# A change to a kernel

A Trainium2 kernel in raw Bass. Each change is traced through the code before it is run; then its result is given, and at the end why.

## The inputs

From the reference program:

~~~python
kernel_name = 'mk_dlrm_tower_d1_rec_r8_7f5029'
~~~

The reference program's inputs, by name, type and shape:

~~~text
dense_ctx: float32 [512, 16]
ids: int32 [512, 39]
tbl_0: float32 [125000, 32]
tbl_1: float32 [1000, 32]
tbl_2: float32 [1250, 32]
tbl_3: float32 [1000, 32]
tbl_4: float32 [1250, 32]
tbl_5: float32 [1250, 32]
tbl_6: float32 [12500, 32]
tbl_7: float32 [1250, 32]
tbl_8: float32 [1250, 32]
tbl_9: float32 [125000, 32]
tbl_10: float32 [1250, 32]
tbl_11: float32 [12500, 32]
tbl_12: float32 [1250, 32]
tbl_13: float32 [12500, 32]
tbl_14: float32 [12500, 32]
tbl_15: float32 [125000, 32]
tbl_16: float32 [1250, 32]
tbl_17: float32 [1000, 32]
tbl_18: float32 [125000, 32]
tbl_19: float32 [125000, 32]
tbl_20: float32 [1250, 32]
tbl_21: float32 [1250, 32]
tbl_22: float32 [12500, 32]
tbl_23: float32 [1250, 32]
tbl_24: float32 [1000, 32]
tbl_25: float32 [12500, 32]
tbl_26: float32 [1000, 32]
tbl_27: float32 [12500, 32]
tbl_28: float32 [1000, 32]
tbl_29: float32 [125000, 32]
tbl_30: float32 [1000, 32]
tbl_31: float32 [12500, 32]
tbl_32: float32 [1250, 32]
tbl_33: float32 [1250, 32]
tbl_34: float32 [1000, 32]
tbl_35: float32 [1250, 32]
tbl_36: float32 [12500, 32]
tbl_37: float32 [12500, 32]
tbl_38: float32 [1000, 32]
W_top1: float32 [757, 512]
b_top1: float32 [512]
W_top2: float32 [512, 256]
b_top2: float32 [256]
W_top3: float32 [256, 1]
L0_rec_w: float32 [32, 741, 32]
~~~

## The kernel

This version passes the check below.

~~~python
import concourse.bass as bass
from concourse import mybir
from contextlib import ExitStack
F = 39
D = 32
B = 512
P = 128
BT = B // P
Q = P // D
NBLK = (F + Q - 1) // Q
ROWS = [125000, 1000, 1250, 1000, 1250, 1250, 12500, 1250, 1250, 125000, 1250, 12500, 1250, 12500, 12500, 125000, 1250,
        1000, 125000, 125000, 1250, 1250, 12500, 1250, 1000, 12500, 1000, 12500, 1000, 125000, 1000, 12500, 1250, 1250,
        1000, 1250, 12500, 12500, 1000]
KH = 125
NHOT = 2
HOT = sorted(range(F), key=lambda f: ROWS[f])[:Q * NHOT]
ORDER = HOT + [f for f in range(F) if f not in HOT]
J = [max(ROWS[ORDER[Q * n + q]] for q in range(Q)) // KH for n in range(NHOT)]
JMAX = max(J)
NPAIR = F * (F - 1) // 2
DENSE = 16
H1, H2 = 512, 256
def pair_index(i, j):
    return i * F - i * (i + 1) // 2 + (j - i - 1)
def plan():
    chunks = []
    for f in range(F):
        n = f // Q
        cross = [(m, [(f, tuple(range(Q)))]) for m in range(n)]
        for m in range(0, n - 1, 2):
            chunks.append((f, cross[m:m + 2]))
        if n % 2:
            if f % 2:
                chunks.append((f, [(n - 1, [(f - 1, tuple(range(Q)))]), cross[n - 1]]))
            elif f == F - 1:
                chunks.append((f, [cross[n - 1], (n, [(Q * n + 1, (0,)), (Q * n + 2, (1,)), (Q * n, (2,))])]))
        if f % Q == Q - 1:
            a = Q * n
            chunks.append((f, [(n, [(a + 1, (0, 2, 3))]), (n, [(a + 2, (0,)), (a, (3,)), (a + 3, (2,))])]))
    return chunks
CHUNKS = plan()
TILES = [t for _, tiles in CHUNKS for t in tiles]
PARTS = [(m, f, qs) for m, parts in TILES for f, qs in parts]
NT, NW = len(TILES), len(PARTS)
FIRST_TILE = [sum(len(t) for _, t in CHUNKS[:k]) for k in range(len(CHUNKS) + 1)]
FIRST_PART = [sum(len(p) for _, t in CHUNKS[:k] for _, p in t) for k in range(len(CHUNKS) + 1)]
PIECE = 16
NPIECE = (NW + PIECE - 1) // PIECE
WC = PIECE * P // Q
ROWS_T = P // Q
KT = (NT + ROWS_T - 1) // ROWS_T
NBATCH = (NT + Q - 1) // Q
TBUF, WRING, EHL, NAT = 3, 3, 3, 3
PRODS = 5
FLUSH = (2, 4, 5)
def z_row(t, q):
    return t // ROWS_T, D * (t % Q) + Q * ((t % ROWS_T) // Q) + q
def batch_of(t):
    return t // Q
def last_chunk_of(batch):
    last = min(Q * batch + Q, NT) - 1
    return next(k for k in range(len(CHUNKS)) if FIRST_TILE[k + 1] > last)
def steps():
    out = [("table", 0)]
    piece = 0
    for n in range(NHOT):
        stacks = [("feature", Q * (n - 1) + q) for q in range(Q)] if n else []
        for j in range(J[n]):
            if stacks and j % 2 == 0:
                out.append(stacks.pop(0))
            out.append(("slice", n, j))
            if n + 1 < NHOT and j == 3:
                out.append(("table", n + 1))
            if j % W_SLICES == W_SLICES - 1:
                out.append(("weights", piece))
                piece += 1
        out += stacks + [("picked", n)]
    layer1 = [(done, (use, m)) for use, done in enumerate(FLUSH) for m in range(H1 // P)]
    next_layer1 = 0
    first_use = [next((k for k, c in enumerate(CHUNKS) if any(g == f for _, p in c[1] for g, _ in p)), len(CHUNKS))
                 for f in range(F)]
    need = [min(first_use[f:]) for f in range(F)]
    split, stack = Q * NHOT, Q * (NHOT - 1)
    def stacked():
        nonlocal stack
        out.append(("feature", stack))
        stack += 1
        if stack > Q * NHOT and (stack % Q == 0 or stack == F):
            out.append(("block", (stack - 1) // Q))
    for k in range(len(CHUNKS)):
        while split < F and need[split] <= k + AHEAD_SPLIT:
            if split - stack >= EHL - 1:
                stacked()
            else:
                out.append(("split", split))
                split += 1
        while stack < F and need[stack] <= k + AHEAD_STACK:
            stacked()
        if piece < NPIECE and k % W_CHUNKS == 0:
            out.append(("weights", piece))
            piece += 1
        out.append(("chunk", k))
        if layer1 and k >= max(last_chunk_of(layer1[0][0] * ROWS_T // Q - 1) + 5, next_layer1):
            out.append(("layer1", *layer1.pop(0)[1]))
            next_layer1 = k + LAYER1_GAP
    for _, unit in layer1:
        out.append(("layer1", *unit))
    return out
LAYER1_GAP = 2
W_SLICES = 4
TOP_AT = 30
W_CHUNKS = 2
WBUF = 2
AHEAD_SPLIT = 5
AHEAD_STACK = 2
STEPS = steps()
SPARE = [s for s in STEPS if s[0] in ("feature", "block", "layer1")]
USE = {s: n for n, s in enumerate(SPARE)}
def tower(nc, dense_t, ids_t, tables, hot_ids, hot_rows, pick_c, w_dense, w1_z, w1_dense, b1_t, w2_t, b2_t, w3_t, ident_c, select_c, out):
    fp32 = mybir.dt.float32
    fp32r = mybir.dt.float32r
    bf16 = mybir.dt.bfloat16
    fp16 = mybir.dt.float16
    int32 = mybir.dt.int32
    ALU = mybir.AluOpType
    ACT = mybir.ActivationFunctionType
    w_split = nc.dram_tensor("w_split", (NPIECE, 2, P, WC), fp32, kind="Internal").ap()
    ctx = ExitStack()
    with ctx:
        def sb(name, shape, dt=fp32):
            return ctx.enter_context(nc.sbuf_tensor(name, shape, dt))
        def sem(name):
            return ctx.enter_context(nc.semaphore(name))
        ids = sb("ids_sb", [P, (F - Q * NHOT) * BT], mybir.dt.int32)
        e_nat = sb("e_nat", [P, NAT, BT, Q, D])
        e_parts = sb("e_parts", [P, EHL, BT, 2, 2, D], fp32r)
        e_stack_hot = sb("e_stack_hot", [P, Q * NHOT, B], fp32r)
        e_blk = sb("e_blk", [P, NBLK, B])
        w_raw = sb("w_raw", [P, WBUF, WC])
        w_parts = sb("w_parts", [P, WBUF, 2, WC], fp32r)
        w_ring = sb("w_ring", [P, WRING, PIECE, P], fp32r)
        prod = sb("prod", [P, PRODS, 2, B])
        z = sb("z", [P, KT, B])
        w1 = sb("w1", [P, KT, H1])
        w1d = sb("w1d", [DENSE, H1])
        dense = sb("dense", [DENSE, B])
        w2 = sb("w2", [P, H1 // P, H2])
        w3 = sb("w3", [P, H2 // P])
        b1 = sb("b1", [P, H1 // P])
        b2 = sb("b2", [P, H2 // P])
        h1 = sb("h1", [P, H1 // P, B])
        h2 = prod[:, 0]
        y = prod[0:1, 1, 0, :]
        ident = sb("ident", [P, P])
        select = sb("select", [P, 2 * D - Q])
        ident_r = sb("ident_r", [P, P], fp32r)
        with ExitStack() as early:
            def early_sb(name, shape, dt):
                return early.enter_context(nc.sbuf_tensor(name, shape, dt))
            table = early_sb("table", [KH, NHOT, Q, JMAX, D], fp32)
            table_parts = early_sb("table_parts", [KH, 2, 3, Q, JMAX, D], bf16)
            hot_ids_16 = early_sb("hot_ids_16", [KH, 2, Q * B], fp16)
            row_of = early_sb("row_of", [KH, NHOT * JMAX], fp32)
            pick_in = early_sb("pick_in", [P, 2, P], fp32)
            pick = early_sb("pick", [P, 2, P], fp32r)
            e_high_t = early_sb("e_high_t", [P, B], fp32r)
            e_low_t = early_sb("e_low_t", [P, B], fp32r)
        e_stack_late = sb("e_stack_late", [P, F - Q * NHOT, B], fp32r)
        hot_ids_in = [a[0:KH, 0:Q, :].rearrange("p a b -> p (a b)").bitcast(int32) for a in (h1, w1)]
        onehot = z[0:KH].rearrange("p a b -> p (a b)").bitcast(bf16).rearrange("p (a b) -> p a b", a=KT // 2)
        def e_stack(f):
            return e_stack_hot[:, f, :] if f < Q * NHOT else e_stack_late[:, f - Q * NHOT, :]
        t_ps = [ctx.enter_context(nc.psum_tensor(f"t_ps{i}", [P, 2, B], fp32)) for i in range(TBUF)]
        z_ps = ctx.enter_context(nc.psum_tensor("z_ps", [P, B], fp32))
        spare = ctx.enter_context(nc.psum_tensor("spare", [P, B], fp32))
        h1_ps = [t_ps[m // 2][:, m % 2, :] for m in range(H1 // P)]
        h2_ps = [t_ps[2][:, m, :] for m in range(H2 // P)]
        y_ps = z_ps[0:1, :]
        ids_in = sem("ids_in")
        row_of_in = sem("row_of_in")
        consts_in = sem("consts_in")
        top_in = sem("top_in")
        table_in = [sem(f"table_in{n}") for n in range(NHOT)]
        hot_ids_arrived = [sem(f"hot_ids_arrived{n}") for n in range(2)]
        pick_ready = sem("pick_ready")
        table_high = sem("table_high")
        table_rest = sem("table_rest")
        table_mid = sem("table_mid")
        table_low = sem("table_low")
        hot_ids_ready = sem("hot_ids_ready")
        onehot_ready = sem("onehot_ready")
        onehot_used = sem("onehot_used")
        picked_out = sem("picked_out")
        hot_high = sem("hot_high")
        hot_low = sem("hot_low")
        gathered = [sem(f"gathered{f}") for f in range(F)]
        pad_zeroed = sem("pad_zeroed")
        e_high = sem("e_high")
        e_low = sem("e_low")
        spare_filled = sem("spare_filled")
        spare_out = sem("spare_out")
        w_raw_in = [sem(f"w_raw_in{i}") for i in range(WBUF)]
        w_high = sem("w_high")
        w_low = sem("w_low")
        w_saved = [sem(f"w_saved{i}") for i in range(WBUF)]
        w_loaded = [sem(f"w_loaded{i}") for i in range(WRING)]
        t_ready = sem("t_ready")
        prod_ready = sem("prod_ready")
        summed = sem("summed")
        z_out = sem("z_out")
        h1_sum = sem("h1_sum")
        h1_added = sem("h1_added")
        h1_ready = sem("h1_ready")
        h2_sum = sem("h2_sum")
        h2_ready = sem("h2_ready")
        y_sum = sem("y_sum")
        y_ready = sem("y_ready")
        y_stored = sem("y_stored")
        def rows_twice(f):
            rows = e_nat[:, f // Q % NAT, :, f % Q, :]
            return bass.AP(rows.tensor, rows.offset, [rows.ap[0], rows.ap[1], [0, 2], rows.ap[2]])
        block = ctx.enter_context(nc.Block())
        @block.gpsimd
        def _(pool):
            nc.gpsimd.memset(e_blk[P - D:P, NBLK - 1, :], 0.0).then_inc(pad_zeroed, 1)
            pool.wait_ge(ids_in, 16)
            def gather(f):
                if f % Q == 0 and f // Q >= NAT + NHOT:
                    pool.wait_ge(spare_filled, USE["block", f // Q - NAT] + 1)
                for bt in range(BT):
                    at = (f - Q * NHOT) * BT + bt
                    pool.indirect_dma_start(
                        out=e_nat[:, f // Q % NAT, bt, f % Q, :], out_offset=None, in_=tables[ORDER[f]],
                        in_offset=bass.IndirectOffsetOnAxis(ap=ids[:, at:at + 1], axis=0),
                    ).then_inc(gathered[f], 16)
            for f in range(Q * NHOT, F):
                gather(f)
        @block.sync
        def _(sp):
            def raw(i):
                sp.dma_start(w_raw[:, i % WBUF, :], w_dense[i]).then_inc(w_raw_in[i % WBUF], 16)
            def load(i):
                sp.wait_ge(w_saved[i % WBUF], 16 * (i // WBUF + 1))
                if i >= WRING:
                    last = PIECE * (i - WRING + 1)
                    sp.wait_ge(t_ready, next(k for k in range(len(CHUNKS)) if FIRST_PART[k + 1] >= last) + 1)
                for s in range(2):
                    piece = w_split[i, s]
                    twice = bass.AP(piece.tensor, piece.offset, [[0, 2], [Q * WC, D], [1, Q * WC]])
                    sp.dma_start(w_ring[2 * D * s:2 * D * (s + 1), i % WRING].bitcast(fp32).rearrange("p a b -> p (a b)"),
                                 twice).then_inc(w_loaded[i % WRING], 16)
            def hot(n):
                for q in range(Q):
                    rows = tables[ORDER[Q * n + q]].rearrange("(p j) x -> p j x", p=KH)
                    sp.dma_start(table[:, n, q, 0:rows.shape[1], :], rows).then_inc(table_in[n], 16)
                every = hot_ids[n]
                every = bass.AP(every.tensor, every.offset, [[0, KH], [1, Q * B]])
                sp.dma_start(hot_ids_in[n % 2], every).then_inc(hot_ids_arrived[n % 2], 16)
            sp.dma_start(ids[:], ids_t).then_inc(ids_in, 16)
            hot(0)
            sp.dma_start(row_of[:], hot_rows).then_inc(row_of_in, 16)
            hot(1)
            sp.dma_start(pick_in[:], pick_c).then_inc(consts_in, 16)
            raw(0)
            sp.dma_start(ident[:], ident_c).then_inc(consts_in, 16)
            sp.dma_start(select[:], select_c).then_inc(consts_in, 16)
            raw(1)
            loaded = 0
            for step in STEPS:
                if step[0] == "weights":
                    i = step[1]
                    sp.wait_ge(w_high, i + 1)
                    sp.wait_ge(w_low, i + 1)
                    sp.dma_start(w_split[i].rearrange("s p x -> p s x"),
                                 w_parts[:, i % WBUF].bitcast(fp32)).then_inc(w_saved[i % WBUF], 16)
                    if i + WBUF < NPIECE:
                        raw(i + WBUF)
                    if loaded < min(i, WRING):
                        load(loaded)
                        loaded += 1
                elif step[0] == "chunk":
                    if WRING <= loaded < NPIECE and FIRST_PART[step[1]] >= PIECE * (loaded - WRING + 1):
                        load(loaded)
                        loaded += 1
                    if step[1] == TOP_AT:
                        sp.wait_ge(hot_ids_ready, NHOT)
                        for tile, source in ((w1, w1_z), (w1d, w1_dense), (dense, dense_t), (w2, w2_t), (w3, w3_t),
                                             (b1, b1_t), (b2, b2_t)):
                            sp.dma_start(tile[:], source).then_inc(top_in, 16)
            sp.wait_ge(y_ready, 1)
            sp.dma_start(out.rearrange("b o -> o b"), y).then_inc(y_stored, 16)
            sp.wait_ge(y_stored, 16)
        @block.scalar
        def _(act):
            z_taken = 0
            top_waited = False
            def take_z():
                nonlocal z_taken
                last = min(ROWS_T // Q * (z_taken + 1), NBATCH)
                act.wait_ge(summed, last)
                nc.scalar.copy(z[:, z_taken, :], z_ps[:]).then_inc(z_out, 1)
                z_taken += 1
            for step in STEPS:
                if step[0] == "weights":
                    i = step[1]
                    act.wait_ge(w_raw_in[i % WBUF], 16 * (i // WBUF + 1))
                    if i >= WBUF:
                        act.wait_ge(w_saved[i % WBUF], 16 * (i // WBUF))
                    nc.scalar.copy(w_parts[:, i % WBUF, 0, :], w_raw[:, i % WBUF, :]).then_inc(w_high, 1)
                elif step[0] == "split":
                    f = step[1]
                    act.wait_ge(gathered[f], 16 * BT)
                    if f >= Q * NHOT + EHL:
                        act.wait_ge(spare_filled, USE["feature", f - EHL] + 1)
                    nc.scalar.copy(e_parts[:, f % EHL, :, :, 0, :], rows_twice(f)).then_inc(e_high, 1)
                elif step[0] == "feature":
                    f = step[1]
                    act.wait_ge(spare_filled, USE[step] + 1)
                    nc.scalar.copy(e_stack(f), spare[:]).then_inc(spare_out, 1)
                elif step[0] == "table":
                    n = step[1]
                    act.wait_ge(table_in[n], 16 * Q)
                    if n >= 2:
                        act.wait_ge(onehot_used, sum(J[:n - 1]))
                    part = [table_parts[:, n % 2, i, :, 0:J[n], :] for i in range(3)]
                    nc.scalar.copy(part[0], table[:, n, :, 0:J[n], :]).then_inc(table_high, 1)
                    act.wait_ge(table_rest, n + 1)
                    nc.scalar.copy(part[1], table[:, n, :, 0:J[n], :]).then_inc(table_mid, 1)
                elif step[0] == "picked":
                    n = step[1]
                    act.wait_ge(onehot_used, sum(J[:n + 1]))
                    nc.scalar.copy(e_blk[:, n, :], z_ps[:]).then_inc(picked_out, 1)
                    act.wait_ge(picked_out, n + 1)
                    if n:
                        act.wait_ge(spare_filled, USE["feature", Q * n - 1] + 1)
                    nc.scalar.copy(e_high_t[:], e_blk[:, n, :]).then_inc(hot_high, 1)
                elif step[0] == "block":
                    n = step[1]
                    rows = min(F - Q * n, Q) * D
                    act.wait_ge(spare_filled, USE[step] + 1)
                    nc.scalar.copy(e_blk[0:rows, n, :], spare[0:rows, :]).then_inc(spare_out, 1)
                elif step[0] == "layer1" and step[1] == 0:
                    m = step[2]
                    if not top_waited:
                        act.wait_ge(top_in, 16 * 7)
                        top_waited = True
                    act.wait_ge(spare_filled, USE[step] + 1)
                    nc.scalar.activation(h1[:, m, :], spare[:], ACT.Identity, bias=b1[:, m:m + 1]).then_inc(spare_out, 1)
                elif step[0] == "chunk":
                    if z_taken < KT - 1 and step[1] >= last_chunk_of(ROWS_T // Q * (z_taken + 1) - 1) + 3:
                        take_z()
            while z_taken < KT:
                take_z()
            for m in range(H1 // P):
                act.wait_ge(h1_added, m + 1)
                nc.scalar.activation(h1[:, m, :], h1[:, m, :], ACT.Relu).then_inc(h1_ready, 1)
            for m in range(H2 // P):
                act.wait_ge(h2_sum, m + 1)
                nc.scalar.activation(h2[:, m, :], h2_ps[m], ACT.Relu, bias=b2[:, m:m + 1]).then_inc(h2_ready, 1)
            act.wait_ge(y_sum, 1)
            nc.scalar.copy(y, y_ps).then_inc(y_ready, 1)
        @block.vector
        def _(dve):
            dve.wait_ge(pad_zeroed, 1)
            for step in STEPS:
                if step[0] == "table":
                    n = step[1]
                    dve.wait_ge(hot_ids_arrived[n % 2], 16 * (n // 2 + 1))
                    nc.vector.tensor_copy(hot_ids_16[:, n % 2, :], hot_ids_in[n % 2]).then_inc(hot_ids_ready, 1)
                    part = [table_parts[:, n % 2, i, :, 0:J[n], :] for i in range(3)]
                    rest = table[:, n, :, 0:J[n], :]
                    dve.wait_ge(table_high, n + 1)
                    nc.vector.tensor_tensor(rest, rest, part[0], ALU.subtract).then_inc(table_rest, 1)
                    dve.wait_ge(table_mid, n + 1)
                    nc.vector.tensor_tensor(part[2], rest, part[1], ALU.subtract).then_inc(table_low, 1)
                elif step[0] == "slice":
                    n, j = step[1:]
                    if (n, j) == (0, 0):
                        dve.wait_ge(row_of_in, 16)
                    dve.wait_ge(hot_ids_ready, n + 1)
                    at = sum(J[:n]) + j
                    if at >= KT // 2:
                        dve.wait_ge(onehot_used, at - KT // 2 + 1)
                    nc.vector.tensor_scalar(onehot[:, at % (KT // 2), :], hot_ids_16[:, n % 2, :],
                                            row_of[:, n * JMAX + j:n * JMAX + j + 1], None,
                                            ALU.is_equal).then_inc(onehot_ready, 1)
                elif step[0] == "picked":
                    n = step[1]
                    if n == 0:
                        dve.wait_ge(consts_in, 16 * 3)
                        nc.vector.tensor_copy(ident_r[:], ident[:])
                        nc.vector.tensor_copy(pick[:], pick_in[:]).then_inc(pick_ready, 1)
                    dve.wait_ge(hot_high, n + 1)
                    nc.vector.tensor_tensor(e_low_t[:], e_blk[:, n, :], e_high_t[:].bitcast(fp32),
                                            ALU.subtract).then_inc(hot_low, 1)
                elif step[0] == "weights":
                    i = step[1]
                    dve.wait_ge(w_high, i + 1)
                    nc.vector.tensor_tensor(w_parts[:, i % WBUF, 1, :], w_raw[:, i % WBUF, :],
                                            w_parts[:, i % WBUF, 0, :].bitcast(fp32), ALU.subtract).then_inc(w_low, 1)
                elif step[0] == "split":
                    f = step[1]
                    dve.wait_ge(e_high, f - Q * NHOT + 1)
                    nc.vector.tensor_tensor(e_parts[:, f % EHL, :, :, 1, :], rows_twice(f),
                                            e_parts[:, f % EHL, :, :, 0, :].bitcast(fp32), ALU.subtract).then_inc(e_low, 1)
                elif step[0] == "chunk":
                    k = step[1]
                    tiles = CHUNKS[k][1]
                    first, n = tiles[0][0], len(tiles)
                    by = e_blk[:, first:first + 2, :]
                    if tiles[-1][0] == first:
                        by = e_blk[:, first:first + 1, :].to_broadcast([P, n, B])
                    dve.wait_ge(t_ready, k + 1)
                    if tiles[-1][0] < NHOT:
                        dve.wait_ge(picked_out, tiles[-1][0] + 1)
                    else:
                        dve.wait_ge(spare_out, USE["block", tiles[-1][0]] + 1)
                    if k >= PRODS:
                        dve.wait_ge(summed, batch_of(FIRST_TILE[k - PRODS + 1] - 1) + 1)
                    nc.vector.tensor_tensor(prod[:, k % PRODS, 0:n, :], t_ps[k % TBUF][:, 0:n, :], by,
                                            ALU.mult).then_inc(prod_ready, 1)
                elif step[0] == "layer1" and step[1] > 0:
                    m = step[2]
                    dve.wait_ge(spare_filled, USE[step] + 1)
                    nc.vector.tensor_tensor(h1[:, m, :], spare[:], h1[:, m, :], ALU.add).then_inc(spare_out, 1)
            for m in range(H1 // P):
                dve.wait_ge(h1_sum, m + 1)
                nc.vector.tensor_tensor(h1[:, m, :], h1_ps[m], h1[:, m, :], ALU.add).then_inc(h1_added, 1)
        @block.tensor
        def _(pe):
            batches = 0
            def sums(upto):
                nonlocal batches
                while batches < NBATCH and last_chunk_of(batches) < upto:
                    b = batches
                    pe.wait_ge(prod_ready, last_chunk_of(b) + 1)
                    per = ROWS_T // Q
                    if b == 0:
                        pe.wait_ge(picked_out, NHOT)
                    elif b % per == 0:
                        pe.wait_ge(z_out, b // per)
                    for t in range(Q * b, min(Q * b + Q, NT)):
                        k = next(k for k in range(len(CHUNKS)) if FIRST_TILE[k + 1] > t)
                        g, at = t % Q, Q * (b % per)
                        last = nc.tensor.matmul(z_ps[D * g:D * (g + 1), :], select[:, D - Q - at:2 * D - Q - at],
                                                prod[:, k % PRODS, t - FIRST_TILE[k], :],
                                                start=(b % per == 0), stop=(b % per == per - 1 or t + Q >= NT))
                    last.then_inc(summed, 1)
                    batches += 1
            def spare_free(step):
                if USE[step]:
                    pe.wait_ge(spare_out, USE[step])
            stacks = 0
            top_waited = False
            for step in STEPS:
                if step[0] == "slice":
                    n, j = step[1:]
                    pe.wait_ge(table_low, n + 1)
                    if n and j == 0:
                        pe.wait_ge(picked_out, n)
                    at = sum(J[:n]) + j
                    pe.wait_ge(onehot_ready, at + 1)
                    for i in range(3):
                        for q in range(Q):
                            last = nc.tensor.matmul(z_ps[D * q:D * (q + 1), :], table_parts[:, n % 2, i, q, j, :],
                                                    onehot[:, at % (KT // 2), q * B:(q + 1) * B],
                                                    start=(j == 0 and i == 0), stop=(j == J[n] - 1 and i == 2))
                    last.then_inc(onehot_used, 1)
                elif step[0] == "feature" and step[1] < Q * NHOT:
                    f = step[1]
                    if f == 0:
                        pe.wait_ge(pick_ready, 1)
                    pe.wait_ge(hot_low, f // Q + 1)
                    spare_free(step)
                    rows = slice(D * (f % Q), D * (f % Q + 1))
                    nc.tensor.matmul(spare[:], pick[rows, 0, :], e_high_t[rows, :], start=True, stop=False)
                    nc.tensor.matmul(spare[:], pick[rows, 1, :], e_low_t[rows, :], start=False,
                                     stop=True).then_inc(spare_filled, 1)
                elif step[0] == "feature":
                    f = step[1]
                    pe.wait_ge(e_low, f - Q * NHOT + 1)
                    spare_free(step)
                    for bt in range(BT):
                        parts = e_parts[:, f % EHL, bt].rearrange("p r s x -> p (r s x)")
                        last = nc.tensor.matmul(spare[:, bt * P:(bt + 1) * P], parts, ident_r[:], start=True, stop=True)
                    last.then_inc(spare_filled, 1)
                elif step[0] == "block":
                    n = step[1]
                    fs = min(F - Q * n, Q)
                    spare_free(step)
                    for bt in range(BT):
                        last = nc.tensor.transpose(spare[0:fs * D, bt * P:(bt + 1) * P],
                                                   e_nat[:, n % NAT, bt, 0:fs, :].rearrange("p f x -> p (f x)"), ident[:])
                    last.then_inc(spare_filled, 1)
                elif step[0] == "layer1":
                    use, m = step[1:]
                    cols = slice(m * P, (m + 1) * P)
                    if not top_waited:
                        pe.wait_ge(top_in, 16 * 7)
                        top_waited = True
                    spare_free(step)
                    pe.wait_ge(z_out, FLUSH[use])
                    kts = range(FLUSH[use - 1] if use else 0, FLUSH[use])
                    if use == 0:
                        nc.tensor.matmul(spare[:], w1d[:, cols], dense[:], start=True, stop=False)
                    for kt in kts:
                        last = nc.tensor.matmul(spare[:], w1[:, kt, cols], z[:, kt, :],
                                                start=(use > 0 and kt == kts[0]), stop=(kt == kts[-1]))
                    last.then_inc(spare_filled, 1)
                elif step[0] == "chunk":
                    k = step[1]
                    sums(k - TBUF + 1)
                    if k >= TBUF:
                        pe.wait_ge(prod_ready, k - TBUF + 1)
                    part = FIRST_PART[k]
                    for n, (m, parts) in enumerate(CHUNKS[k][1]):
                        for at, (f, qs) in enumerate(parts):
                            i = part // PIECE
                            if part % PIECE == 0:
                                pe.wait_ge(w_loaded[i % WRING], 32 * (i // WRING + 1))
                            if USE["feature", f] + 1 > stacks:
                                stacks = USE["feature", f] + 1
                                pe.wait_ge(spare_out, stacks)
                            last = nc.tensor.matmul(t_ps[k % TBUF][:, n, :], w_ring[:, i % WRING, part % PIECE, :],
                                                    e_stack(f), start=(at == 0), stop=(at == len(parts) - 1))
                            part += 1
                    last.then_inc(t_ready, 1)
            sums(len(CHUNKS))
            pe.wait_ge(z_out, KT)
            for m in range(H1 // P):
                for kt in range(FLUSH[-1], KT):
                    last = nc.tensor.matmul(h1_ps[m], w1[:, kt, m * P:(m + 1) * P], z[:, kt, :],
                                            start=(kt == FLUSH[-1]), stop=(kt == KT - 1))
                last.then_inc(h1_sum, 1)
            for kt in range(H1 // P):
                pe.wait_ge(h1_ready, kt + 1)
                for m in range(H2 // P):
                    last = nc.tensor.matmul(h2_ps[m], w2[:, kt, m * P:(m + 1) * P], h1[:, kt, :],
                                            start=(kt == 0), stop=(kt == H1 // P - 1))
                    if kt == H1 // P - 1:
                        last.then_inc(h2_sum, 1)
            for m in range(H2 // P):
                pe.wait_ge(h2_ready, m + 1)
                last = nc.tensor.matmul(y_ps, w3[:, m:m + 1], h2[:, m, :], start=(m == 0), stop=(m == H2 // P - 1))
            last.then_inc(y_sum, 1)
def lay_out(inputs):
    import numpy as np
    def array(name):
        return np.ascontiguousarray(inputs[name])
    arrays = {f"tbl_{f}": array(f"tbl_{f}") for f in range(F)}
    ids = array("ids")[:, ORDER]
    arrays["hot_ids"] = np.ascontiguousarray(ids.T[:Q * NHOT].reshape(NHOT, Q * B))
    arrays["ids"] = np.ascontiguousarray(ids.reshape(BT, P, F).transpose(1, 2, 0)[:, Q * NHOT:].reshape(P, -1))
    arrays["dense"] = np.ascontiguousarray(array("dense_ctx").T)
    w = array("L0_rec_w")
    parts = np.zeros((D, NPIECE * PIECE, Q, D), w.dtype)
    for n, (m, f, qs) in enumerate(PARTS):
        for q in qs:
            a, b = ORDER[f], ORDER[Q * m + q]
            parts[:, n, q, :] = w[:, pair_index(b, a), :] if b < a else w[:, pair_index(a, b), :].T
    arrays["w"] = np.ascontiguousarray(parts.reshape(D, NPIECE, Q * WC).transpose(1, 0, 2).reshape(NPIECE, P, WC))
    w1 = array("W_top1")
    w1_z = np.zeros((P, KT, H1), w1.dtype)
    for t, (m, parts_) in enumerate(TILES):
        kt = z_row(t, 0)[0]
        for f, qs in parts_:
            for q in qs:
                a, b = ORDER[f], ORDER[Q * m + q]
                w1_z[z_row(t, q)[1], kt] = w1[pair_index(min(a, b), max(a, b))]
    arrays["w1_z"] = w1_z
    arrays["w1_dense"] = np.ascontiguousarray(w1[NPAIR:])
    arrays["b1"] = np.ascontiguousarray(array("b_top1").reshape(H1 // P, P).T)
    arrays["w2"] = np.ascontiguousarray(array("W_top2").reshape(H1 // P, P, H2).transpose(1, 0, 2))
    arrays["b2"] = np.ascontiguousarray(array("b_top2").reshape(H2 // P, P).T)
    arrays["w3"] = np.ascontiguousarray(array("W_top3").reshape(H2 // P, P).T)
    arrays["ident"] = np.eye(P, dtype=np.float32)
    select = np.zeros((P, 2 * D - Q), np.float32)
    for q in range(Q):
        select[D * q:D * (q + 1), D - Q + q] = 1.0
    arrays["select"] = select
    row_of = np.zeros((KH, NHOT, JMAX), np.float32)
    for n in range(NHOT):
        row_of[:, n, :J[n]] = np.arange(KH * J[n]).reshape(KH, J[n])
    arrays["hot_rows"] = row_of.reshape(KH, NHOT * JMAX)
    pick = np.zeros((Q, D, 2, 2, 2, D), np.float32)
    for s in range(2):
        for x in range(D):
            pick[:, x, s, :, s, x] = 1.0
    arrays["pick"] = pick.reshape(P, 2, P)
    return arrays
def kernel(**inputs):
    import concourse.bacc as _bacc
    from concourse import mybir as _mybir
    from concourse.bass_utils import run_bass_kernel_spmd as _run
    nc = _bacc.Bacc("TRN2", target_bir_lowering=False, num_devices=1)
    arrays = {f"in_{name}": a for name, a in lay_out(inputs).items()}
    aps = {name: nc.dram_tensor(name, a.shape, _mybir.dt.from_np(a.dtype), kind="ExternalInput").ap()
           for name, a in arrays.items()}
    out = nc.dram_tensor("out_y", (B, 1), _mybir.dt.float32, kind="ExternalOutput").ap()
    tower(nc, aps["in_dense"], aps["in_ids"], [aps[f"in_tbl_{f}"] for f in range(F)],
          aps["in_hot_ids"], aps["in_hot_rows"], aps["in_pick"], aps["in_w"], aps["in_w1_z"],
          aps["in_w1_dense"], aps["in_b1"], aps["in_w2"], aps["in_b2"], aps["in_w3"], aps["in_ident"],
          aps["in_select"], out)
    r = _run(nc, [arrays], core_ids=[0])
    return r.results[0]["out_y"]
~~~

## The check

Each version is built for the chip and then run in the instruction-level simulator with its race detector on. The run must end, and the outputs must be finite and agree with the reference within bounds. A version can fail by a data race, a semaphore race, a deadlock, NaN or inf, wrong values, a read of memory that it has not written, or a refusal by the build. The simulator fills memory that was never written with NaN and refuses most reads of bytes that still belong to an earlier tile. The race detector takes semaphore waits and drains, with what follows from them, as order. Queue order serves between TensorE's matmuls and transposes, except in the row-tile case below; on another engine it does not order a compute instruction's write after an earlier compute instruction's read, whatever the distance. It also counts as data races, when nothing orders them, two engines on one PSUM bank and 32-partition quadrant, reads included; two matmuls from different row tiles of one tiling mode into one bank and quadrant; and two Pool instructions in which different Q7 cores both read or both write the same 16 partitions, the cores being counted from each operand's start partition. A wait on an engine's compute instruction covers its earlier compute instructions. Most reads of SBUF or PSUM bytes last written under another tensor's name are refused, padding included.

## Change 1, to the kernel above

~~~diff
--- before.py
+++ after.py
@@ -106,13 +106,13 @@
     for _, unit in layer1:
         out.append(("layer1", *unit))
     return out
-LAYER1_GAP = 2
+LAYER1_GAP = 3
 W_SLICES = 4
 TOP_AT = 30
 W_CHUNKS = 2
 WBUF = 2
 AHEAD_SPLIT = 5
-AHEAD_STACK = 2
+AHEAD_STACK = 3
 STEPS = steps()
 SPARE = [s for s in STEPS if s[0] in ("feature", "block", "layer1")]
 USE = {s: n for n, s in enumerate(SPARE)}
~~~

### Trace

1. Hunk line one: `LAYER1_GAP = 2` becomes 3. It moves the ("layer1", use, m) entries in STEPS, and so the USE numbers, the order on `spare`, and the counts of `spare_filled`/`spare_out`; it touches `h1`. Line two: `AHEAD_STACK = 2` becomes 3. It moves ("feature", f) and ("block", n) entries earlier, touching `e_parts`, `e_stack_late`, `e_blk`, `e_nat`. No size or bank changes.

2. Chunk numbers. Cross tiles are 4*(0+...+8)+3*9 = 171; diagonals are 9*2+1 = 19; NT = 190. Every chunk from `plan()` holds two tiles, so there are 95 chunks, 0..94. KT = 6, NBATCH = 48, and `last_chunk_of(b)` is 2b+1, with batch 47 ending at 94.

3. Where does layer1 fall now? Use 0 begins at last_chunk_of(15)+5 = 36: chunks 36, 39, 42, 45. Use 1 begins at 63+5 = 68: 68, 71, 74, 77. Use 2 begins at 79+5 = 84: 84, 87, 90, 93 (formerly 84, 86, 88, 90). All twelve fit in the loop, the last one after chunk 93 and before chunk 94.

4. Can layer1 starve for z? PE waits `pe.wait_ge(z_out, FLUSH[use])`, i.e. 2, 4, 5. ACT runs `take_z` at chunk steps 34, 66 and 82 for these (31+3, 63+3, 79+3), earlier in STEPS than 36, 68, 84. Their `summed` counts 16, 32, 40 come from `sums(k - TBUF + 1)` at PE chunks 34, 66, 82, before those chunks' own matmuls. No cycle arises. The weights for layer1 start loading at `TOP_AT` 30, still before 36.

5. Is the final `h1` add ordered after the last DVE layer1 add? This deserves care, because the Trainium skill's VectorE page says the drain does not make a same-engine read-after-write safe. DVE adds to h1[:, 3] after chunk 93, increments `spare_out`, and no later spare user waits for that count. Next DVE performs chunk 94, raising `prod_ready` to 95. `sums(len(CHUNKS))` waits prod_ready 95 for batch 47, which covers the earlier DVE add. PE then increments `h1_sum`, and DVE executes `dve.wait_ge(h1_sum, m + 1)` before reading. Closed, with exactly one chunk to spare.

6. Earlier uses of h1[m]: ACT writes in use 0, DVE adds in uses 1 and 2. Each waits `spare_filled, USE[step] + 1`; PE's fill waits `spare_out` at USE[step], so the preceding evacuation is complete. The same chain keeps `spare` free of overlap between PE, ACT and DVE, and orders increments made by two engines. USE is derived from the new STEPS everywhere, so no count is stale.

7. Feature steps, first trips. Initially split = 8, stack = 4. At k = 0 the split loop stacks 4, 5, 6, splits 8, stacks 7, splits 9. need[8] = 4, above 0+3, so nothing extra. At k = 1, need[10] = 6: it stacks 8, splits 10; need[9] = 5 is above 4. At k = 2 it stacks 9, splits 11. Here the change does nothing yet; later, where needs lie further apart, a stack moves one chunk earlier.

8. Can a stack overtake its split? The split loop exits with everything of need <= k+5 split, and the stack loop takes only need <= k+3, so `pe.wait_ge(e_low, f - Q * NHOT + 1)` always has its producer earlier in STEPS.

9. Ring `e_parts`, 3 slots: ACT waits `spare_filled, USE["feature", f - EHL] + 1`. At a split, split - stack <= 1, so feature f-3 is earlier in the list. Ring `e_nat`: group n >= 5 waits for block n-3. At the split of 4n, stack >= 4n-1, so block n-2 and earlier are already listed; earlier blocks only help. The block transposes follow all features of the group, whose e_low waits also cover the gathers and both readers of `e_nat`.

10. Does `e_stack_late` overwrite `early` buffers sooner? Feature 8 still follows features 4..7, the last readers of `pick`, `e_high_t`, `e_low_t`; ACT writes it only after PE's fill. Table, row_of and hot_ids_16 reads are covered through `onehot_ready`/`table_low` and PE's fill.

11. DVE's block wait, `spare_out, USE["block", ...] + 1`, and PE's `stacks` wait both point backwards in STEPS. Weight steps keep their position relative to chunks, so SP's loads are unchanged; ACT and DVE walk STEPS in the same list order as PE, so no crossing wait appears.

12. Weighing: no race, cycle or uninitialised read was found. The riskiest new access is the h1[:, 3] read after the add moved to chunk 93, closed by the `prod_ready` wait for chunk 94 and `dve.wait_ge(h1_sum, m + 1)`. The forecast is a pass.

Verdict before the run: it passes the check (chance of passing: 94 in 100).

### Result

The version passed the check.

## Why change 1 passed

A near version failed with a data race:

~~~text
RaceCondition: Single-core race (core 0)
READ(h1) without proper synchronization with prior op WRITE(h1) which is DVE instruction #174, but this READ is only synchronized with DVE instructions through #173.
Prior Instruction I-1394 : DVE TensorTensor wait:S[spare_filled]>=59 out=[dt.float32@h1_set+1536:[[2048, 128], [1, 512]]] in=[dt.float32@spare_set:[[512, 128], [1, 512]], dt.float32@h1_set+1536:[[2048, 128], [1, 512]]] op=AluOpType.add  update:S[spare_out]++1
[cut]
~~~

From that version to this one:

~~~diff
--- before.py
+++ after.py
@@ -107,5 +107,5 @@
         out.append(("layer1", *unit))
     return out
-LAYER1_GAP = 4
+LAYER1_GAP = 3
 W_SLICES = 4
 TOP_AT = 30
@@ -113,5 +113,5 @@
 WBUF = 2
 AHEAD_SPLIT = 5
-AHEAD_STACK = 2
+AHEAD_STACK = 3
 STEPS = steps()
 SPARE = [s for s in STEPS if s[0] in ("feature", "block", "layer1")]
~~~

The weak point is the last `layer1` add, (use 2, m 3), whose result DVE reads again in the closing loop. DVE order alone does not protect that read: the Trainium skill's VectorE page says the drain does not make a same-engine read after write safe.

With `LAYER1_GAP = 3`, use 2 is listed at chunks 84, 87, 90, 93. DVE then still runs chunk 94. In `sums(len(CHUNKS))` PE waits `pe.wait_ge(prod_ready, last_chunk_of(b) + 1)`, 95 for batch 47, which covers the earlier add. `dve.wait_ge(h1_sum, m + 1)` hands that order to DVE.

At gap 4 the places are 84, 88, 92, and the fourth would need chunk 96. The last chunk is 94, so `for _, unit in layer1:` puts it after every chunk, behind the last `prod_ready` increment. The message fits: `spare_filled` 59 is the last of 39 features, 8 blocks and 12 layer1 steps, and `h1_set+1536` is m = 3. Order reaches only DVE #173, likely chunk 94, and the write is #174. The unnamed reader is likely the closing DVE add for m = 3. No wait on `spare_out` 59 exists.

The trace in hindsight. The forecast was right. Step 5 decided it: it found that no later spare user waits for the last count, and that `prod_ready` 95 covers the add placed after chunk 93. Step 3's positions recount correctly, as do 95 chunks, 48 batches and the `take_z` chunks 34, 66, 82. The near version's failure confirms step 5's remark that one chunk is to spare. The pass leaves no race reported over the earlier stacking of steps 7 to 11; it says nothing of the chip.

To carry over. When a spacing constant moves steps of a generated schedule, compute where the last one lands, and check that its own increment, or that of a later compute instruction on that engine, is still waited for, and that order handed to the engine of the next access, before that access (on the same engine an explicit drain between the two serves too).
